# A change to a kernel

A Trainium2 kernel in raw Bass. Each change is traced through the code before it is run; then its result is given, and at the end why.

## The kernel

This version passes the check below. Parts that the changes do not touch are left out, as marked.

~~~python
from contextlib import ExitStack
import numpy as np
import concourse.bass as bass
from concourse import mybir
ALU = mybir.AluOpType
ACT = mybir.ActivationFunctionType
AXIS = mybir.AxisListType
F32 = mybir.dt.float32
F32R = mybir.dt.float32r
BF16 = mybir.dt.bfloat16
I32 = mybir.dt.int32
U8 = mybir.dt.uint8
P = 128
BATCH, TOK, D = 16, 256, 256
TT, DT = TOK // P, D // P
HEADS = 16
PAIRS, QUADS = HEADS // 2, HEADS // 4
DH0, DH1 = 64, D // HEADS
INNER = HEADS * DH0
FF = 1024
SLOT = 32
HALF = 64
# ... lines 23 to 30 stand in the diff
STREAM = {**dict.fromkeys(("columns", "mask_in"), "x"),
          **dict.fromkeys(("A", "q", "k", "v", "kc", "vc", "wo", "mask", "ln0", "x_in", "res0", "save_c"), "a"),
          **dict.fromkeys(("B", "x1T", "ks", "qs", "vs", "os", "res1"), "b"),
          **dict.fromkeys(("C", "ln1", "x2T", "qc", "res2", "value_c"), "c"),
          **dict.fromkeys(("oc", "ln2", "x3T", "h", "hd", "y", "ln3", "res3", "store"), "m")}
LN_STEPS = {"ln0": 1, "ln1": 1, "ln2": 1, "ln3": 3}
NEXT = {"a": "b", "b": "c", "c": "m"}
LAST = {"a": 1, "b": 2, "b2": 1, "c": 3, "c2": 2, "c3": 1, "m": 4, "m2": 3, "m3": 2, "m4": 1}
HOME = {"c3": "B"}
class Line:
# ... lines 41 to 47 left out
    def advance(self, jobs):
        g, pairs, steps = self.places, self.pairs, self.steps
        if g - 1 in pairs:
            steps.append(("R",) + pairs[g - 1])
        if g - BLOCKS in pairs:
            steps.append(("D",) + pairs[g - BLOCKS])
        steps.extend(jobs)
        old = pairs.get(g - LAG - 1)
        quad = old and old[1] % 2 and (old[0], old[1] // 2, old[2])
        if quad:
            steps.append(("W",) + quad)
        if g in pairs:
            steps.append(("X",) + pairs[g])
        if quad:
            steps.append(("AV",) + quad)
        self.places += 1
def schedule(present, carried):
    def step(kind, name, i=0, stream=None):
        return kind, name, i, stream or STREAM[name]
    job = lambda name, i=0, stream=None: step("J", name, i, stream)
    half = lambda name: step("H", name)
    ln = lambda name: step("LN", name)
    res = lambda name, i: step("N", name, i)
    dma = lambda what, s: ("DMA", what, s, STREAM[s])
    io = lambda name: step("IO", name)
# ... lines 73 to 75 left out
    order = [(name, 2 * q + j) for name, q in
             zip("AAABCBACBBCC", (0, 1, 2, 0, 0, 1, 3, 1, 2, 3, 2, 3)) for j in range(2)]
    first = [job("q", 0, "x"), job("k", 0, "x"), job("q", 1, "x"), job("k", 1, "x")]
    wo = [half("wo"), job("wo"), ln("ln0")]
    os = [job("os")]
    closed = "c" in present
# ... lines 82 to 110 stand in the diff
        after = {place: [x for x in jobs if x[1:3] not in (("res0", 0), ("x_in", 0), ("mask_in", 0))] for place, jobs in after.items()}
        after["A", 0] = [job("k", 1)] + after["A", 0]
        head += [res("res0", 0), io("mask_in")]
    if present == {"x"}:
        first = first[:3]
    steps += here(head)
    line = Line(steps, carried)
    for o in order:
        if STREAM[o[0]] in present:
            line.score(*step("S", *o)[1:])
            line.advance(here(after[o]))
        else:
            steps += here(after[o])
    if not closed:
        for _ in range(LAG + 1):
            line.advance([])
        steps += here(wo + os + first)
    return steps
def last_schedule(carried):
    steps = []
    job = lambda stream, name, i=0: ("J", name, i, stream)
    half = lambda stream, name: ("H", name, 0, stream)
    ln = lambda stream, name: ("LN", name, 0, stream)
    res = lambda stream, name, i: ("N", name, i, stream)
    dma = lambda stream, what, s: ("DMA", what, s, stream)
    io = lambda stream, name: ("IO", name, 0, stream)
# ... lines 137 to 195 stand in the diff
            if stream == "c3" and p == 0:
# ... lines 197 to 204 stand in the diff
              io("m3", "store"), job("m4", "h", 0), job("m4", "hd"), res("m4", "res3", 0), res("m4", "res3", 1),
              job("m4", "h", 1), job("m4", "h", 2), half("m4", "y"), job("m4", "y"), ln("m4", "ln3"), io("m4", "store")]
    return steps
class Body:
    def __init__(self, batches, before=None, base=None):
        self.batches = {s: n for s, n in batches.items() if n is not None}
        self.before = before
        self.base = base or (before.end if before else (0, 0))
        self.present = set(self.batches)
# ... lines 214 to 224 left out
    def place(self, step):
        _, name, p, stream = step
        if ("S", name, p, stream) in self.pairs:
            return self.base[0] + self.pairs.index(("S", name, p, stream))
        return self.base[0] - len(self.before.pairs) + self.before.pairs.index(("S", name, p, STREAM[name]))
    def quad(self, step):
        return self.place(step) // 2
    def pair_at(self, place):
        i = place - self.base[0]
        body = self if i >= 0 else self.before
        pair = body.pairs[i]
        return pair, body.batch(pair)
    def slot(self, step, ring):
        return self.place(step) % ring
# ... lines 239 to 251 left out
def program(nc, io):
    with ExitStack() as ctx:
        def sb(name, shape, dt=F32):
            return ctx.enter_context(nc.sbuf_tensor(name, shape, dt))
        def sem(name):
            return ctx.enter_context(nc.semaphore(name))
        wq0, wk0, wv0 = (sb(n, [P, DT, INNER]) for n in ("wq0", "wk0", "wv0"))
        wo0 = sb("wo0", [P, INNER // P, D])
        w1 = {n: sb("w_" + n, [P, DT, D]) for n in ("q", "k", "v", "o", "cq", "ck", "cv", "co")}
# ... lines 261 to 266 left out
        row = {n: sb("row_" + n, [P, D]) for n in
# ... lines 268 to 271 left out
        own = sb("own", [P, 2])
        mask_u8 = sb("mask_u8", [P, TT, TOK], U8)
        mask_a = sb("mask_a", [P, TT, TOK], BF16)
        mask_b = sb("mask_b", [P, TT, TOK], BF16)
        x_t, c_t = sb("x_t", [P, DT, TOK]), sb("c_t", [P, DT, TOK])
        q0 = sb("q0", [P, PAIRS // 2, TOK])
# ... lines 278 to 288 stand in the diff
        v_next = sb("v_next", [P, TT, D])
        ctx1 = {s: sb("ctx1_" + s, [P, DT, TOK]) for s in "BC"}
        res = {n: sb("res_" + n, [P, TT, D]) for n in ("ln0", "ln1", "ln2", "ln3")}
        x1_t, x2_t, x3_t = sb("x1_t", [P, DT, TOK]), sb("x2_t", [P, DT, TOK]), sb("x3_t", [P, DT, TOK])
        lns = ("ln0", "ln1", "ln2", "ln3")
        stats = {s: sb("stats_" + s, [P, TT, 6]) for s in lns}
# ... lines 295 to 303 left out
        two = lambda t: t[:, :].rearrange("p (a n) -> p a n", a=2)
        w_in = {n: sem("w_in_" + n) for n in ("bias0", "bias_v", "bo0", "out0", "attn1", "mlp", "small", "mask")}
        w_in0 = {n: [sem(f"w_in_{n}0_{i}") for i in range(4)] for n in "qkv"}
        x_in, m_in = sem("x_in"), sem("m_in")
        x_cols_in, c_cols_in = sem("x_cols_in"), sem("c_cols_in")
        out_done = sem("out_done")
# ... lines 310 to 316 stand in the diff
        pool_step = sem("pool_step")
        att = "ABC"
        small = len(col) - 3 + 2 + len(row) - 1 + 3
        SAVES, PARTS, SPREADS = 4, 4, 8
        scored = {s: sem("scored_" + s) for s in att}
        masked = {s: sem("masked_" + s) for s in att}
        exped = {s: sem("exped_" + s) for s in att}
        recipd = {s: sem("recipd_" + s) for s in att}
        normed = {s: sem("normed_" + s) for s in att}
        flipped = sem("flipped")
        landed = [sem(f"landed{i}") for i in range(T_RING)]
        weighed = {s: sem("weighed_" + s) for s in att}
        ctx_out = {s: sem("ctx_out_" + s) for s in att}
        filled = {n: sem("filled_" + n) for n in {**DVE_JOBS, **ACT_JOBS}}
        taken = {n: sem("taken_" + n) for n in {**DVE_JOBS, **ACT_JOBS}}
        q_high = {s: sem("q_high_" + s) for s in "BC"}
        k_high = {s: sem("k_high_" + s) for s in "BC"}
        k_saved = sem("k_saved")
        spread_k = {s: sem("spread_k_" + s) for s in "BC"}
        spread_q = {s: sem("spread_q_" + s) for s in "BC"}
        v_saved, v_loaded = sem("v_saved"), sem("v_loaded")
        k_parts = nc.dram_tensor("k_parts", (BATCH, 2, PARTS, DH1, PAIRS, TOK), F32)
        v_kept = nc.dram_tensor("v_kept", (BATCH, P, TT, D), F32)
        ln_dve = {n: sem("dve_" + n) for n in lns}
        ln_out = {n: sem("out_" + n) for n in lns}
        ln_rstd = {n: sem("rstd_" + n) for n in lns}
        res_ready = {n: sem("ready_" + n) for n in lns}
# ... lines 344 to 350 left out
        def count(b, per, n):
            return b * per + n
# ... lines 353 to 358 left out
        BIAS1 = {"qs": "q", "qc": "cq", "ks": "k", "kc": "ck"}
        def place(p):
            return 4 * (p // 4) + 2 * (p % 2) + (p // 2) % 2
        def score_bank(body, step, i):
            return ps_s[(2 * body.place(step) + i) % 4]
# ... lines 364 to 374 left out
        def _(sp):
            def load_mask(body, step):
# ... lines 377 to 380 left out
                sp.dma_start(mask_u8[:, :, :].unsqueeze(1), m_d[:, bass.ds(b, 1)]).then_inc(m_in, 16)
            def load_residual(body, step):
                b = body.batch(step)
                sp.wait_ge(taken["x1T"], count(b - 1, 1, 1))
                sp.wait_ge(res_ready["ln1"], count(b - 1, 2, 2))
                sp.dma_start(res["ln0"][:, :, :].unsqueeze(1), x_d[:, bass.ds(b, 1)]).then_inc(x_in, 16)
            def load_columns(body, step):
# ... lines 388 to 391 left out
                sp.dma_start(x_t[:, :, :].unsqueeze(1), x_cols[:, bass.ds(b, 1)]).then_inc(x_cols_in, 16)
                for n in ("k", "v", "kc", "vc"):
                    sp.wait_ge(filled[n], count(b - 1, jobs_of(n), jobs_of(n)))
                sp.dma_start(c_t[:, :, :].unsqueeze(1), c_cols[:, bass.ds(b, 1)]).then_inc(c_cols_in, 16)
            def store(body, step):
                b = body.batch(step)
                sp.wait_ge(ln_out["ln3"], count(b, 3, 3))
                sp.dma_start(o_d[:, bass.ds(b, 1)], res["ln3"][:, :, :].unsqueeze(1)).then_inc(out_done, 16)
            def save_cross(body, step):
                b = body.batch(step)
                sp.wait_ge(taken["kc"], count(b, 1, 1))
                for part in range(PARTS):
                    sp.dma_start(k_parts[bass.ds(b, 1), :, part].rearrange("b e r c t -> (r c) b e t"),
                                 k_hl[:, part % 2].unsqueeze(1)).then_inc(k_saved, 16)
                sp.wait_ge(taken["vc"], count(b, 1, 1))
                sp.dma_start(v_kept[bass.ds(b, 1)].rearrange("b p t d -> p b t d"),
                             v_next[:, :, :].unsqueeze(1)).then_inc(v_saved, 16)
            def load_values(body, step):
                b = body.batch(step)
                sp.wait_ge(v_saved, count(b, 16, 16))
                home = HOME.get(step[3], "C")
                if home == "B":
                    sp.wait_ge(weighed["B"], count(b, QUADS, QUADS))
                elif not (isinstance(b, int) and b == 0):
                    sp.wait_ge(weighed["C"], count(b - 1, QUADS, QUADS))
                sp.dma_start(v1[home][:, :, :].unsqueeze(1),
                             v_kept[bass.ds(b, 1)].rearrange("b p t d -> p b t d")).then_inc(v_loaded, 16)
            def home_free(s, b, home):
                if s != home:
                    sp.wait_ge(scored["B"], count(b, HEADS, HEADS))
                elif not (isinstance(b, int) and b == 0):
                    sp.wait_ge(scored[s], count(b - 1, HEADS, HEADS))
            def spread_keys(b):
                sp.wait_ge(taken["ks"], count(b, 1, 1))
                home_free("B", b, "B")
# ... lines 427 to 441 stand in the diff
                for part in range(PARTS):
                    if part % 2 == 0:
                        sp.wait_ge((q_high[s], taken["qs" if s == "B" else "qc"])[part // 2], count(b, 1, 1))
                    for e in range(2):
                        row = HALF * e + DH1 * part
# ... lines 447 to 460 stand in the diff
                cols = slice(i * D, (i + 1) * D)
                for w, n in ((wq0, "q"), (wk0, "k"), (wv0, "v")):
                    sp.dma_start(w[:, :, cols], wide(L0 + "W" + n)[:, :, cols]).then_inc(w_in0[n][i], 16)
                    if i == 0 and n == "q":
                        sp.dma_start(mask_u8[:, :, :], m_d[:, 0]).then_inc(m_in, 16)
                if i == 0:
                    sp.dma_start(res["ln0"][:, :, :], x_d[:, 0]).then_inc(x_in, 16)
                    sp.dma_start(row["bo0"][:, :], io[L0 + "bo"].partition_broadcast(P)).then_inc(w_in["bo0"], 16)
            sp.dma_start(h_t[:, 0:TT, :].bitcast(I32), io["mask_SxS_ik1"].rearrange("(t p) k -> p t k", p=P)
                         ).then_inc(w_in["mask"], 16)
# ... lines 471 to 476 left out
            for n in w1:
                if n in ("o", "co"):
                    by_rows = io[f"{L1}{n}_w"].rearrange("(e g q) n -> e q g n", e=2, q=HALF)
                    for e in range(2):
                        sp.dma_start(w1[n][HALF * e:HALF * (e + 1), :, :], by_rows[e]).then_inc(w_in["attn1"], 16)
                else:
                    sp.dma_start(unsorted.get(n, w1[n])[:, :, :], wide(f"{L1}{n}_w")).then_inc(w_in["attn1"], 16)
# ... lines 484 to 489 left out
            for n in sorted_bias:
                sp.wait_ge(bias_sorted, 16 * DT * len(sorted_bias))
# ... lines 492 to 498 left out
            for n, src in (("g0", L0 + "gamma"), ("b0", L0 + "beta"),
                           ("g1", L1 + "ln1_g"),
                           ("b1", L1 + "ln1_b"), ("g2", L1 + "ln2_g"), ("b2", L1 + "ln2_b"),
                           ("g3", L1 + "ln3_g"), ("b3", L1 + "ln3_b")):
                sp.dma_start(row[n][:, :], io[src].partition_broadcast(P)).then_inc(w_in["small"], 16)
            for n, src in (("o", L1 + "o_b"), ("co", L1 + "co_b"), ("l2", L1 + "lin2_b")):
                sp.dma_start(landing[n], io[src].partition_broadcast(P)).then_inc(w_in["small"], 16)
            sp.dma_start(wl1[:, :, :], wide(L1 + "lin1_w")).then_inc(w_in["mlp"], 16)
# ... lines 507 to 513 stand in the diff
                    elif step[0] == "DMA":
                        what, s, b = step[1], step[2], body.batch(step)
                        home = HOME.get(step[3], s)
                        if what == "q":
                            spread_queries(s, b, home)
# ... lines 519 to 524 left out
        def _(pe):
# ... lines 526 to 530 left out
            def product(out, lhs, rhs):
                n = len(lhs)
                for i in range(n):
                    last = nc.tensor.matmul(out, lhs[i], rhs[i], start=i == 0, stop=i == n - 1)
                return last
            def transposes(ps, src):
                for d in range(DT):
                    for t in range(TT):
                        last = nc.tensor.transpose(ps[:, d, t * P:(t + 1) * P],
                                                   src[:, t, d * P:(d + 1) * P], ident[:, :])
                return last
            def columns_out(ps, w, first, src):
                for m in range(2):
                    c = (first + m) * P
# ... lines 545 to 550 stand in the diff
                    last = product(ps[:, t, :], [src[:, d, t * P:(t + 1) * P] for d in range(n)],
                                   [w[:, d, :] for d in range(n)])
                return last
            def first_half(body, step):
                _, name, _, _ = step
                b = body.batch(step)
                ps = two(bank_of(body, step))
                wait_bank_free(body, ("J",) + step[1:])
                if name == "wo":
                    pe.wait_ge(ctx_out["A"], count(b, QUADS, QUADS))
# ... lines 561 to 563 left out
                else:
                    pe.wait_ge(taken["h"], count(b, 3, 3))
                    pe.wait_ge(taken["hd"], count(b, 1, 1))
                    tokens_out(ps, h_t, wl2, [0])
            def job(body, step):
                _, name, i, _ = step
# ... lines 570 to 572 left out
                first = isinstance(b, int) and b == 0
                ps = two(bank_of(body, step))
                if name not in ("wo", "y"):
                    wait_bank_free(body, step)
                if name in ("q", "k"):
# ... lines 578 to 584 stand in the diff
                        pe.wait_ge(w_in0["v"][i], 16)
                    last = tokens_out(ps, c_t, wv0[:, :, i * D:(i + 1) * D])
# ... lines 587 to 593 stand in the diff
                    last = tokens_out(ps, c_t, w1["cv"])
                elif name == "wo":
                    last = tokens_out(ps, k0_ctx, wo0, [1])
                elif name in ("x1T", "x2T", "x3T"):
                    ln = "ln" + str(int(name[1]) - 1)
                    pe.wait_ge(ln_out[ln], count(b, 1, 1))
# ... lines 600 to 606 stand in the diff
                elif name == "vs":
                    pe.wait_ge(taken["x1T"], count(b, 1, 1))
                    last = tokens_out(ps, x1_t, w1["v"])
                elif name in ("os", "oc"):
                    s = "B" if name == "os" else "C"
                    pe.wait_ge(ctx_out[s], count(b, QUADS, QUADS))
                    last = tokens_out(ps, ctx1[s], w1["o" if name == "os" else "co"])
                elif name in ("h", "hd"):
                    pe.wait_ge(taken["x3T"], count(b, 1, 1))
# ... lines 616 to 621 left out
            def scores(body, step):
                _, s, p, _ = step
                b = body.batch(step)
                if s == "A":
                    pe.wait_ge(taken["q"], count(b, 4, p // 2 + 1))
# ... lines 627 to 647 stand in the diff
                        last = nc.tensor.matmul(two(score_bank(body, step, e))[:, t, :], q[r, t * P:(t + 1) * P], k[r],
                                                start=True, stop=True)
                        if t == TT - 1:
                            last.then_inc(scored[s], 1)
# ... lines 652 to 662 stand in the diff
                if s == "A":
                    pe.wait_ge(taken["v"], count(b, 4, quad + 1))
                elif s == "B":
                    pe.wait_ge(taken["vs"], count(b, 1, 1))
                else:
                    pe.wait_ge(v_loaded, count(b, 16, 16))
                past = body.earlier(step, 1, lambda x: x[0] == "W")
                if past:
                    (_, s0, quad0, _), b0 = past
                    pe.wait_ge(ctx_out[s0], count(b0, QUADS, quad0 + 1))
# ... lines 673 to 694 left out
        def _(act):
# ... lines 696 to 699 left out
            def job(body, step):
                _, name, i, _ = step
                if name not in ACT_JOBS:
                    return
                b = body.batch(step)
                ps = two(bank_of(body, step))
                act.wait_ge(filled[name], count(b, jobs_of(name), i + 1))
                if name == "v":
                    nc.scalar.activation(v0[:, :, i % 2 * D:(i % 2 + 1) * D], ps, ACT.Copy).then_inc(taken[name], 1)
                    return
                if name == "vc":
                    if not (isinstance(b, int) and b == 0):
                        act.wait_ge(v_saved, count(b - 1, 16, 16))
                    nc.scalar.activation(v_next[:, :, :], ps, ACT.Copy).then_inc(taken[name], 1)
                    return
                if name in ("x1T", "x2T", "x3T"):
                    n = str(int(name[1]) - 1)
                    out = {"x1T": x1_t, "x2T": x2_t, "x3T": x3_t}[name]
                    for d in range(DT):
                        last = nc.scalar.activation(out[:, d, :], ps[:, d, :], ACT.Identity,
                                                    bias=col["b" + n][:, d:d + 1],
                                                    scale=col["g" + n][:, d:d + 1])
                    last.then_inc(taken[name], 1)
                    return
                out, bias = (k0_ctx, col["bk0"]) if name == "k" else (h_t, col["l1"])
                for m in range(2):
                    c = 2 * i + m
                    last = nc.scalar.activation(out[:, c, :], ps[:, m, :],
                                                ACT.Relu if name == "h" else ACT.Identity,
                                                bias=bias[:, c:c + 1])
                last.then_inc(taken[name], 1)
            def exps(body, step):
# ... lines 732 to 741 stand in the diff
                    last.then_inc(exped[s], 1)
            def evac_weighed(body, step):
                _, s, quad, _ = step
                b = body.batch(step)
                if s == "A":
                    act.wait_ge(weighed[s], count(b, QUADS, quad + 1))
# ... lines 748 to 754 left out
                elif quad % 2 == 0:
                    act.wait_ge(weighed[s], count(b, QUADS, quad + 1))
# ... lines 757 to 768 left out
        def _(dve):
# ... lines 770 to 772 left out
            dve.wait_ge(out_done, 16)
            nc.vector.memset(mv["ln0"][:, :, :], 0.0).then_inc(dve_const, 1)
            dve.wait_ge(ident_ready, 1)
            for f in range(2):
                last = nc.vector.tensor_reduce(
# ... lines 778 to 787 stand in the diff
                for n, bias in (("b0", "o"), ("b1", "co"), ("b2", "l2")):
                    last = nc.vector.tensor_tensor(row[n][:, :], row[n][:, :], landing[bias], ALU.add)
                last.then_inc(dve_const, 1)
                dve.wait_ge(w_in["mask"], 16)
                nc.vector.tensor_scalar(mask_b[:, :, :], h_t[:, 0:TT, :].bitcast(I32), 0.0, -BIG,
# ... lines 793 to 795 left out
            def held(value):
                return value if isinstance(value, int) else dve.to_reg(value)
            def job(body, step):
                _, name, i, _ = step
                if name == "mask":
                    b = body.batch(step)
                    dve.wait_ge(m_in, count(b, 16, 16))
                    nc.vector.tensor_scalar(mask_a[:, :, :], mask_u8[:, :, :], 0.0, -BIG,
                                            ALU.not_equal, ALU.mult).then_inc(mask_read, 1)
                if name not in DVE_JOBS:
                    return
                b = body.batch(step)
                ps = two(bank_of(body, step))
                dve.wait_ge(filled[name], count(b, jobs_of(name), i + 1))
                if name == "q":
                    bias = col["bq0"][:, 2 * i:2 * i + 2].unsqueeze(2).to_broadcast([P, DT, TOK])
                    nc.vector.tensor_tensor(q0[:, 2 * (i % 2):2 * (i % 2) + 2, :], ps, bias, ALU.add
                                            ).then_inc(taken[name], 1)
                elif name == "vs":
                    nc.vector.tensor_copy(v1["B"][:, :, :], ps).then_inc(taken[name], 1)
                elif name in BIAS1:
                    split(body, step, ps)
                elif name == "hd":
                    for m in range(2):
                        c = FF // P - 2 + m
                        last = nc.vector.tensor_scalar(h_t[:, c, :], ps[:, m, :], col["l1"][:, c:c + 1],
                                                       0.0, ALU.add, ALU.max)
                    last.then_inc(taken[name], 1)
                else:
                    residual(name, b, ps)
            def split(body, step, ps):
# ... lines 827 to 835 left out
                if past:
# ... lines 837 to 839 left out
                    dve.wait_ge(saved, count(b0, n, n))
# ... lines 841 to 849 left out
            def residual(name, b, ps):
# ... lines 851 to 854 left out
                nc.vector.tensor_tensor(y[:, :, :], ps, y[:, :, :], ALU.add).then_inc(taken[name], 1)
# ... lines 856 to 859 left out
                value = held(count(b, 2, 1))
                dve.wait_ge(dve_const, 1)
                dve.wait_ge(ln_dve[ln], value)
# ... lines 863 to 881 left out
            def extremes(body, step):
                _, s, p, _ = step
                b = body.batch(step)
                slot = body.slot(step, P_RING)
                n = body.place(step)
                if n >= P_RING:
# ... lines 888 to 903 stand in the diff
            def reciprocals(body, step):
                _, s, p, _ = step
                slot = body.slot(step, P_RING)
                dve.wait_ge(exped[s], count(body.batch(step), HEADS, 2 * p + 2))
# ... lines 908 to 919 stand in the diff
                if s == "A" or quad % 2 == 0:
                    return
                b = body.batch(step)
                o = quad // 2
                dve.wait_ge(weighed[s], count(b, QUADS, quad + 1))
                dve.wait_ge(ctx_out[s], count(b, QUADS, quad))
# ... lines 926 to 935 left out
        def _(pool):
# ... lines 937 to 942 left out
            def sort_weights():
                pool.wait_ge(w_in["attn1"], 16 * (len(w1) + 2))
# ... lines 945 to 951 left out
            def job(body, step):
                _, name, i, _ = step
                if body.present == {"x", "a"} and (name, i) == ("k", 3):
                    sort_weights()
                if name not in LN_AFTER:
                    return
                ln = LN_AFTER[name]
                b = body.batch(step)
                pool.wait_ge(ln_dve[ln], count(b, 2, 2))
                nc.gpsimd.tensor_tensor(var_eps[ln][:, :], mv[ln][:, :, 1], eps[:, :],
                                        ALU.add).then_inc(ln_rstd[ln], 1)
                pool.wait_ge(ln_rstd[ln], count(b, 2, 1))
                nc.gpsimd.tensor_tensor(rstd[ln][:, :], var_eps[ln][:, :], minus_half[:, :],
                                        ALU.pow).then_inc(ln_rstd[ln], 1)
            def next_residual(body, step):
                _, name, half, _ = step
# ... lines 968 to 982 left out
                if n == 0:
                    pool.wait_ge(x_in, count(b, 16, 16))
# ... lines 985 to 989 left out
            def normalize(body, step):
                _, s, p, _ = step
                slot = body.slot(step, P_RING)
                pool.wait_ge(recipd[s], count(body.batch(step), PAIRS, p + 1))
                for e in range(2):
                    rows = prob[:, slot, e]
                    nc.gpsimd.tensor_tensor(rows, rows, recip[:, slot, e].unsqueeze(2)
                                            .to_broadcast([P, TT, TOK]), ALU.mult).then_inc(normed[s], 1)
# ... lines 998 to 1004 left out
_OUT = (BATCH, TOK, D)
def kernel(**inputs):
    import concourse.bacc as bacc
    from concourse.bass_utils import run_bass_kernel_spmd
    nc = bacc.Bacc("TRN2", target_bir_lowering=False, num_devices=1, dynamic_dma_scratch_size=1024)
# ... lines 1010 to 1015 stand in the diff
    program(nc, io)
    return run_bass_kernel_spmd(nc, [arrays], core_ids=[0]).results[0]["out"]
~~~

## The check

Each version is built for the chip and then run in the instruction-level simulator with its race detector on. The run must end, and the outputs must be finite and agree with the reference within bounds. A version can fail by a data race, a semaphore race, a deadlock, NaN or inf, wrong values, a read of memory that it has not written, or a refusal by the build. The simulator fills memory that was never written with NaN and refuses most reads of bytes that still belong to an earlier tile. The race detector takes semaphore waits and drains, with what follows from them, as order. Queue order serves between TensorE's matmuls and transposes, except in the row-tile case below; on another engine it does not order a compute instruction's write after an earlier compute instruction's read, whatever the distance. It also counts as data races, when nothing orders them, two engines on one PSUM bank and 32-partition quadrant, reads included; two matmuls from different row tiles of one tiling mode into one bank and quadrant; and two Pool instructions in which different Q7 cores both read or both write the same 16 partitions, the cores being counted from each operand's start partition. A wait on an engine's compute instruction covers its earlier compute instructions. Most reads of SBUF or PSUM bytes last written under another tensor's name are refused, padding included.

## Change 1, to the kernel above

~~~diff
--- before.py
+++ after.py
@@ -23,8 +23,8 @@
 EPS = 1e-5
 BIG = 2.0 ** 127
 SCALE = {"A": DH0 ** -0.5, "B": DH1 ** -0.5, "C": DH1 ** -0.5}
-P_RING, B_RING, T_RING = 3, 2, 4
-LAG, BLOCKS = 3, 2
+P_RING, B_RING, T_RING = 3, 2, 2
+LAG, BLOCKS = 4, 2
 DVE_JOBS = {"q": 4, "kc": 1, "wo": 1,
             "qs": 1, "ks": 1, "vs": 1, "os": 1, "qc": 1, "oc": 1, "hd": 1, "y": 1}
 ACT_JOBS = {"k": 4, "v": 4, "vc": 1, "x1T": 1, "x2T": 1, "x3T": 1, "h": 3}
@@ -82,29 +82,29 @@
     late = [job("os", 0, "c")] * bool(carried)
     head = [dma("k", "C"), job("x1T"), job("mask")]
     after = {
-        ("A", 0): late + [dma("k", "B"), job("ks"), dma("q", "B")],
-        ("A", 1): [job("qs"), ln("ln1"), job("v", 0)],
-        ("A", 2): [job("x2T"), job("q", 2), job("qc"), io("value_c")],
-        ("A", 3): [job("k", 2), dma("q", "C"), job("v", 1)],
-        ("A", 4): [job("oc"), job("vs")],
-        ("A", 5): [ln("ln2")],
-        ("B", 0): [job("x3T"), job("v", 2)],
-        ("B", 1): [res("res3", 0), res("res3", 1), job("h", 0)],
-        ("C", 0): [job("hd")],
-        ("C", 1): [job("h", 1), job("q", 3), res("res2", 0), res("res2", 1)],
-        ("B", 2): [],
+        ("A", 0): [job("ks")],
+        ("A", 1): late + [job("qs"), dma("k", "B")],
+        ("A", 2): [job("v", 0), ln("ln1"), job("q", 2), dma("q", "B")],
+        ("A", 3): [job("x2T"), job("k", 2), job("v", 1)],
+        ("A", 4): [job("qc"), job("vs")],
+        ("A", 5): [job("oc"), dma("q", "C")],
+        ("B", 0): [ln("ln2"), io("value_c")],
+        ("B", 1): [job("x3T"), job("v", 2), res("res3", 0), res("res3", 1)],
+        ("C", 0): [job("h", 0)],
+        ("C", 1): [job("hd"), job("q", 3), res("res2", 0), res("res2", 1)],
+        ("B", 2): [job("h", 1)],
         ("B", 3): [res("res1", 0), job("k", 3), job("h", 2)],
         ("A", 6): [half("y"), res("res1", 1)],
-        ("A", 7): [io("x_in")],
-        ("C", 2): [job("y")],
-        ("C", 3): [io("mask_in"), job("kc"), res("res0", 0)],
-        ("B", 4): [job("v", 3), io("save_c"), io("store"), job("vc")],
-        ("B", 5): [io("columns"), ln("ln3")],
-        ("B", 6): [half("wo")] * closed,
-        ("B", 7): [job("wo")] * closed,
-        ("C", 4): [job("k", 0, "x")] * closed,
-        ("C", 5): [job("q", 0, "x")] * closed,
-        ("C", 6): [job("q", 1, "x"), ln("ln0")] * closed,
+        ("A", 7): [],
+        ("C", 2): [job("y"), io("x_in")],
+        ("C", 3): [io("mask_in"), job("kc")],
+        ("B", 4): [job("v", 3), job("vc"), res("res0", 0)],
+        ("B", 5): [io("columns"), io("save_c"), ln("ln3")],
+        ("B", 6): [],
+        ("B", 7): [half("wo")] * closed + [io("store")],
+        ("C", 4): [job("wo")] * closed,
+        ("C", 5): [job("k", 0, "x")] * closed,
+        ("C", 6): [job("q", 0, "x"), job("q", 1, "x"), ln("ln0")] * closed,
         ("C", 7): [job("k", 1, "x")] * closed,
     }
     if present == {"x", "a"}:
@@ -137,59 +137,59 @@
     steps += [dma("c", "k", "C"), job("b", "x1T"), job("a", "mask")]
     places = [
         ("A", "a", [
-            [job("c", "os"), job("b", "ks"), dma("b", "k", "B"), ln("c", "ln1")],
-            [job("b", "qs"), dma("b", "q", "B")],
-            [job("c", "x2T"), job("c", "qc"), dma("c", "q", "C"), job("a", "v", 0)],
-            [job("a", "k", 2), job("a", "q", 2)],
-            [job("m", "oc"), job("b", "vs")],
-            [io("c", "value_c"), ln("m", "ln2"), job("a", "k", 3), job("a", "q", 3)],
-            [job("m", "x3T"), job("a", "v", 1), job("a", "v", 2), res("m", "res3", 0)],
-            [job("m", "h", 0), res("m", "res3", 1)]]),
+            [job("b", "ks")],
+            [job("c", "os"), job("b", "qs"), dma("b", "k", "B")],
+            [dma("b", "q", "B"), ln("c", "ln1"), job("a", "v", 0), job("a", "q", 2)],
+            [job("c", "x2T"), job("a", "k", 2)],
+            [job("c", "qc"), job("b", "vs")],
+            [job("m", "oc"), dma("c", "q", "C"), job("a", "k", 3), job("a", "q", 3)],
+            [io("c", "value_c"), ln("m", "ln2"), job("a", "v", 1)],
+            [job("m", "x3T"), job("a", "v", 2), res("m", "res3", 0), res("m", "res3", 1)]]),
         ("B", "b", [
-            [job("a", "v", 3), res("c", "res2", 0)],
-            [job("m", "h", 1), res("c", "res2", 1)],
+            [job("m", "h", 0), res("c", "res2", 0)],
+            [job("a", "v", 3), job("m", "h", 1), res("c", "res2", 1)],
             [job("a", "kc"), res("b", "res1", 0)],
-            [job("m", "hd"), res("b", "res1", 1), io("a", "x_in")],
+            [job("m", "hd"), res("b", "res1", 1)],
+            [job("a", "vc"), io("a", "x_in")],
             [res("a", "res0", 0), half("a", "wo"), job("a", "wo")],
-            [ln("a", "ln0"), job("a", "vc")],
-            [io("a", "save_c"), job("b2", "x1T"), job("m", "h", 2)],
-            [job("b2", "ks"), job("b2", "qs")]]),
+            [io("a", "save_c"), ln("a", "ln0"), job("m", "h", 2)],
+            [job("b2", "x1T")]]),
         ("C", "c", [
-            [dma("b2", "k", "B"), dma("b2", "q", "B")],
-            [half("m", "y")],
-            [job("m", "y")],
+            [half("m", "y"), job("b2", "ks")],
+            [job("b2", "qs"), dma("b2", "k", "B")],
+            [job("m", "y"), dma("b2", "q", "B")],
             [],
-            [job("b", "os"), job("b2", "vs")],
-            [ln("c2", "ln1"), ln("m", "ln3")],
-            [io("m", "store"), job("c2", "x2T")],
-            [job("c2", "qc"), dma("c2", "k", "C")]]),
+            [],
+            [job("b", "os"), job("b2", "vs"), ln("m", "ln3")],
+            [ln("c2", "ln1"), io("m", "store")],
+            [job("c2", "x2T"), dma("c2", "k", "C")]]),
         ("B", "b2", [
+            [job("c2", "qc")],
             [dma("c2", "q", "C")],
             [],
             [],
             [],
             [job("m2", "oc"), io("c2", "value_c")],
             [ln("m2", "ln2")],
-            [job("m2", "x3T"), res("m2", "res3", 0)],
-            [dma("c3", "k", "C"), res("m2", "res3", 1), res("c2", "res2", 0)]]),
+            [job("m2", "x3T"), res("m2", "res3", 0), res("m2", "res3", 1)]]),
         ("C", "c2", [
+            [job("m2", "h", 0), dma("c3", "k", "C"), res("c2", "res2", 0)],
             [res("c2", "res2", 1)],
             [job("m2", "hd"), res("b2", "res1", 0)],
             [res("b2", "res1", 1)],
-            [job("m2", "h", 0)],
+            [job("m2", "h", 1)],
             [job("b2", "os")],
             [ln("c3", "ln1")],
-            [job("c3", "x2T"), job("c3", "qc"), io("c3", "value_c")],
-            [dma("c3", "q", "C"), job("m2", "h", 1)]]),
+            [job("c3", "x2T"), job("c3", "qc"), dma("c3", "q", "C"), io("c3", "value_c")]]),
         ("C", "c3", [
             [],
             [],
             [ln("m2", "ln3")],
             [io("m2", "store")],
+            [],
             [job("m3", "oc")],
             [ln("m3", "ln2")],
-            [job("m3", "x3T"), res("m3", "res3", 0)],
-            [job("m3", "h", 0), res("m3", "res3", 1)]])]
+            [job("m3", "x3T"), res("m3", "res3", 0), res("m3", "res3", 1)]])]
     line = Line(steps, carried)
     for name, stream, jobs in places:
         for p in range(PAIRS):
@@ -197,8 +197,9 @@
                 steps += [job("m2", "h", 2), half("m2", "y"), job("m2", "y")]
             line.score(name, p, stream)
             line.advance(jobs[p])
-    line.advance([job("m3", "h", 1), res("c3", "res2", 0)])
-    line.advance([job("m3", "h", 2), res("c3", "res2", 1)])
+    line.advance([job("m3", "h", 0), res("c3", "res2", 0)])
+    line.advance([job("m3", "h", 1), res("c3", "res2", 1)])
+    line.advance([job("m3", "h", 2)])
     line.advance([job("m3", "hd")])
     line.advance([])
     steps += [job("m4", "oc"), half("m3", "y"), ln("m4", "ln2"), job("m3", "y"), job("m4", "x3T"), ln("m3", "ln3"),
@@ -278,11 +279,11 @@
         k0_ctx = sb("k0_ctx", [P, PAIRS, TOK])
         v0 = sb("v0", [P, TT, INNER // 2])
         prob = sb("prob", [P, P_RING, 2, TT, TOK])
-        blocks = sb("blocks", [P, B_RING, 4, 2 * TT * TT * SLOT])
-        prob_b = sb("prob_b", [P, T_RING, 4, 2 * TT * TT * SLOT])
+        blocks = sb("blocks", [P, B_RING, 4, 2, 2 * TT * TT * SLOT])
+        prob_b = sb("prob_b", [P, T_RING, 4, 2, 2 * TT * TT * SLOT])
         ext, sums, recip = (sb(n, [P, P_RING, 2, TT]) for n in ("ext", "sums", "recip"))
         k_hl, q_hl = sb("k_hl", [P, 2, DT, TOK]), sb("q_hl", [P, 2, DT, TOK])
-        k4 = {s: sb("k4_" + s, [P, 2, PAIRS, TOK], F32R) for s in "BC"}
+        k4 = {s: sb("k4_" + s, [P, PAIRS, TOK], F32R) for s in "BC"}
         q4 = {s: sb("q4_" + s, [P, PAIRS, TOK], F32R) for s in "BC"}
         h_t = sb("h_t", [P, FF // P, TOK])
         v1 = {s: sb("v1_" + s, [P, TT, D]) for s in "BC"}
@@ -310,7 +311,6 @@
         ident_ready = sem("ident_ready")
         dve_const = sem("dve_const")
         own_ready = sem("own_ready")
-        halves_cleared = sem("halves_cleared")
         w_sorted, bias_sorted = sem("w_sorted"), sem("bias_sorted")
         mask_read = sem("mask_read")
         mask_b_ready = sem("mask_b_ready")
@@ -427,15 +427,13 @@
                 for part in range(PARTS):
                     for e in range(2):
                         row = HALF * e + DH1 * part
-                        sp.dma_start(k4["B"][row:row + DH1, e].bitcast(F32), k_hl[:, part % 2, e]
+                        sp.dma_start(k4["B"][row:row + DH1].bitcast(F32), k_hl[:, part % 2, e]
                                      ).then_inc(spread_k["B"], 16)
             def load_keys(b, home):
                 sp.wait_ge(k_saved, count(b, 16 * SAVES, 16 * SAVES))
                 home_free("C", b, home)
-                for e in range(2):
-                    sp.dma_start(k4[home][HALF * e:HALF * (e + 1), e].bitcast(F32),
-                                 k_parts[bass.ds(b, 1)].rearrange("b e a r c t -> e (b a r) c t")[e]
-                                 ).then_inc(spread_k["C"], 16)
+                sp.dma_start(k4[home][:, :, :].bitcast(F32),
+                             k_parts[bass.ds(b, 1)].rearrange("b e a r c t -> (b e a r) c t")).then_inc(spread_k["C"], 16)
             def spread_queries(s, b, home):
                 parts = q_hl if s == "B" else k_hl
                 home_free(s, b, home)
@@ -447,14 +445,15 @@
                         sp.dma_start(q4[home][row:row + DH1].bitcast(F32), parts[:, part // 2, e]
                                      ).then_inc(spread_q[s], 16)
             def exchange(body, step):
-                n = body.place(step)
-                sp.wait_ge(flipped, n + 1)
-                if n >= T_RING:
-                    (_, s0, p0, _), b0 = body.pair_at(n - T_RING)
+                quad = body.quad(step)
+                sp.wait_ge(flipped, 2 * quad + 2)
+                if quad >= T_RING:
+                    (_, s0, p0, _), b0 = body.pair_at(2 * (quad - T_RING))
                     sp.wait_ge(weighed[s0], count(b0, QUADS, p0 // 2 + 1))
                 for q in range(4):
-                    sp.dma_start(prob_b[:, n % T_RING, q, :], blocks[q * SLOT:(q + 1) * SLOT, n % B_RING]
-                                 ).then_inc(landed[n % T_RING], 16)
+                    sp.dma_start(prob_b[:, quad % T_RING, q].rearrange("p j x -> p (j x)"),
+                                 blocks[q * SLOT:(q + 1) * SLOT, quad % B_RING].rearrange("r g j x -> r g (j x)")
+                                 ).then_inc(landed[quad % T_RING], 64 // 4)
             sp.dma_start(x_t[:, :, :], x_cols[:, 0]).then_inc(x_cols_in, 16)
             sp.dma_start(c_t[:, :, :], c_cols[:, 0]).then_inc(c_cols_in, 16)
             for i in range(4):
@@ -507,7 +506,7 @@
             sp.dma_start(wl2[:, :, :], wide(L1 + "lin2_w")).then_inc(w_in["mlp"], 16)
             for body in bodies():
                 for step in body.steps:
-                    if step[0] == "D":
+                    if step[0] == "D" and step[2] % 2:
                         exchange(body, step)
                     elif step[0] == "IO":
                         {"mask_in": load_mask, "x_in": load_residual, "columns": load_columns, "store": store, "save_c": save_cross, "value_c": load_values}[step[1]](body, step)
@@ -545,6 +544,13 @@
                     last = product(ps[:, m, :], [w[:, d, c:c + P] for d in range(DT)],
                                    [src[:, d, :] for d in range(DT)])
                 return last
+            def keys_out(ps, w, first, src):
+                for m in range(2):
+                    c = (first + m) * P
+                    last = product(ps[:, m, :].rearrange("p (k g r) -> p k g r", k=TT, r=SLOT),
+                                   [w[:, d, c:c + P] for d in range(DT)],
+                                   [src[:, d, :].rearrange("p (k r g) -> p k g r", k=TT, r=SLOT) for d in range(DT)])
+                return last
             def tokens_out(ps, src, w, only=range(TT)):
                 n = src.shape[1]
                 for t in only:
@@ -578,7 +584,10 @@
                     pe.wait_ge(x_cols_in if name == "q" else c_cols_in, count(b, 16, 16))
                     if first:
                         pe.wait_ge(w_in0[name][i], 16)
-                    last = columns_out(ps, wq0 if name == "q" else wk0, 2 * i, x_t if name == "q" else c_t)
+                    if name == "q":
+                        last = columns_out(ps, wq0, 2 * i, x_t)
+                    else:
+                        last = keys_out(ps, wk0, 2 * i, c_t)
                 elif name == "v":
                     pe.wait_ge(c_cols_in, count(b, 16, 16))
                     if first:
@@ -587,7 +596,7 @@
                 elif name == "kc":
                     if first:
                         pe.wait_ge(w_sorted, len(unsorted))
-                    last = columns_out(ps, w1["ck"], 0, c_t)
+                    last = keys_out(ps, w1["ck"], 0, c_t)
                 elif name == "vc":
                     if first:
                         pe.wait_ge(w_in["attn1"], 16 * (len(w1) + 2))
@@ -600,7 +609,7 @@
                     last = transposes(ps, res[ln])
                 elif name in ("qs", "ks"):
                     pe.wait_ge(taken["x1T"], count(b, 1, 1))
-                    last = columns_out(ps, w1[BIAS1[name]], 0, x1_t)
+                    last = (keys_out if name == "ks" else columns_out)(ps, w1[BIAS1[name]], 0, x1_t)
                 elif name == "qc":
                     pe.wait_ge(taken["x2T"], count(b, 1, 1))
                     last = columns_out(ps, w1["cq"], 0, x2_t)
@@ -627,21 +636,15 @@
                     pe.wait_ge(taken["k"], count(b, 4, p // 2 + 1))
                     q, k = q0[:, p % 4, :], k0_ctx[:, p, :]
                 else:
-                    pe.wait_ge(halves_cleared, 1)
-                    n = 16 * SPREADS if s == "B" else 32
+                    n = 16 * SPREADS if s == "B" else 16
                     pe.wait_ge(spread_k[s], count(b, n, n))
                     pe.wait_ge(spread_q[s], count(b, 16 * SPREADS, 16 * SPREADS))
                     home = HOME.get(step[3], s)
-                    q, k = q4[home][:, place(p), :], k4[home][:, :, place(p), :]
+                    q, k = q4[home][:, place(p), :], k4[home][:, place(p), :]
                 past = body.earlier(step, 2, lambda x: x[0] == "S")
                 if past:
                     (_, s0, p0, _), b0 = past
                     pe.wait_ge(masked[s0], count(b0, HEADS, 2 * p0 + 2))
-                if s != "A":
-                    for t in range(TT):
-                        nc.tensor.matmul(two(score_bank(body, step, t)), q[:, t * P:(t + 1) * P], k,
-                                         start=True, stop=True).then_inc(scored[s], 1)
-                    return
                 for t in range(TT):
                     for e in range(2):
                         r = slice(HALF * e, HALF * (e + 1))
@@ -652,11 +655,10 @@
             def weigh(body, step):
                 _, s, quad, _ = step
                 b = body.batch(step)
-                first = body.place(("S", s, 2 * quad, step[3]))
-                for n in (first, first + 1):
-                    pe.wait_ge(landed[n % T_RING], 64 * (n // T_RING + 1))
-                by_query = [prob_b[:, n % T_RING].rearrange("p q (e t k r) -> p e k t q r", e=2, t=TT, k=TT)
-                            for n in (first, first + 1)]
+                n = body.quad(("S", s, 2 * quad, step[3]))
+                pe.wait_ge(landed[n % T_RING], 64 * (n // T_RING + 1))
+                by_query = [prob_b[:, n % T_RING, :, j].rearrange("p q (e t k r) -> p e k t q r", e=2, t=TT, k=TT)
+                            for j in range(2)]
                 def weighted(out, w, j, e, kt, **tile):
                     return nc.tensor.matmul(out.rearrange("p (t q r) -> p t q r", t=TT, r=SLOT), w,
                                             by_query[j][:, e, kt], start=kt == 0, stop=kt == TT - 1, **tile)
@@ -732,10 +734,9 @@
                 _, s, p, _ = step
                 b = body.batch(step)
                 slot = body.slot(step, P_RING)
-                for i in range(2):
-                    act.wait_ge(masked[s], count(b, HEADS, 2 * p + i + 1))
-                    for j in range(2):
-                        e, t = (i, j) if s == "A" else (j, i)
+                for e in range(2):
+                    act.wait_ge(masked[s], count(b, HEADS, 2 * p + e + 1))
+                    for t in range(TT):
                         tile = prob[:, slot, e, t, :]
                         last = nc.scalar.activation(tile, tile, ACT.Exp, bias=ext[:, slot, e, t:t + 1],
                                                     scale=-1.0, accum_out=sums[:, slot, e, t:t + 1])
@@ -778,10 +779,6 @@
                     own[:, f:f + 1], ident[:, :].rearrange("p (j f r) -> p f j r", f=2, r=DH1)[:, f],
                     AXIS.XY, ALU.add)
             last.then_inc(own_ready, 1)
-            for s in "BC":
-                for e in range(2):
-                    last = nc.vector.memset(k4[s][HALF * e:HALF * (e + 1), 1 - e].bitcast(F32), 0.0)
-            last.then_inc(halves_cleared, 1)
             dve.wait_ge(w_in["bias0"], 32)
             def constants_of_layer1():
                 dve.wait_ge(w_in["small"], 16 * small)
@@ -888,16 +885,15 @@
                     dve.wait_ge(flipped, n - P_RING + 1)
                 if s == "A" and p == 0:
                     dve.wait_ge(mask_read, count(b, 1, 1))
-                for i in range(2):
-                    value = held(count(b, HEADS, 2 * p + i + 1))
+                for e in range(2):
+                    value = held(count(b, HEADS, 2 * p + e + 1))
                     dve.wait_ge(dve_const, 1)
                     dve.wait_ge(scored[s], value)
-                    for j in range(2):
-                        e, t = (i, j) if s == "A" else (j, i)
+                    for t in range(TT):
                         mask = {"A": mask_a[:, t, :], "B": mask_b[:, t, :],
                                 "C": zero[:, :].to_broadcast([P, TOK])}[s]
                         last = nc.vector.tensor_tensor_reduce(
-                            out=prob[:, slot, e, t, :], in0=two(score_bank(body, step, i))[:, j, :], in1=mask,
+                            out=prob[:, slot, e, t, :], in0=two(score_bank(body, step, e))[:, t, :], in1=mask,
                             scale=-SCALE[s], scalar=BIG, op0=ALU.add, op1=ALU.min,
                             accum_out=ext[:, slot, e, t:t + 1])
                     last.then_inc(masked[s], 1)
@@ -908,12 +904,12 @@
                 nc.vector.reciprocal(recip[:, slot], sums[:, slot]).then_inc(recipd[s], 1)
             def turn_blocks(body, step):
                 _, s, p, _ = step
-                n = body.place(step)
+                quad = body.quad(step)
                 dve.wait_ge(normed[s], count(body.batch(step), HEADS, 2 * p + 2))
-                if n >= B_RING:
-                    dve.wait_ge(landed[(n - B_RING) % T_RING], 64 * ((n - B_RING) // T_RING + 1))
-                src = prob[:, body.slot(step, P_RING)].rearrange("p e t (k r g) -> p (e t k) g r", k=TT, r=SLOT)
-                out = blocks[:, n % B_RING].rearrange("p g (m q) -> p m g q", q=SLOT)
+                if quad >= B_RING and p % 2 == 0:
+                    dve.wait_ge(landed[(quad - B_RING) % T_RING], 64 * ((quad - B_RING) // T_RING + 1))
+                src = prob[:, body.slot(step, P_RING)].rearrange("p e t (k g r) -> p (e t k) g r", k=TT, r=SLOT)
+                out = blocks[:, quad % B_RING, :, p % 2].rearrange("p g (m q) -> p m g q", q=SLOT)
                 nc.vector.transpose(out, src).then_inc(flipped, 1)
             def evac_weighed(body, step):
                 _, s, quad, _ = step
@@ -1010,6 +1006,9 @@
     arrays = {n: np.ascontiguousarray(a) for n, a in inputs.items() if n != "ctx_1024"}
     for n, a in (("x_cols", inputs["x"]), ("ctx_cols", inputs["ctx_1024"])):
         arrays[n] = np.ascontiguousarray(np.swapaxes(np.asarray(a), 1, 2))
+    for n in ("mask_BxSxS2_bf0", "mask_SxS_ik1"):
+        a = arrays[n].reshape(*arrays[n].shape[:-1], TT, SLOT, P // SLOT)
+        arrays[n] = np.ascontiguousarray(np.swapaxes(a, -1, -2)).reshape(arrays[n].shape)
     io = {n: nc.dram_tensor(n, a.shape, mybir.dt.from_np(a.dtype), kind="ExternalInput").ap()
           for n, a in arrays.items()}
     io["out"] = nc.dram_tensor("out", _OUT, F32, kind="ExternalOutput").ap()
~~~

### Trace

**Step 1. Hunks in order.**
- Constants: `T_RING` 4 to 2, `LAG` 3 to 4.
- `schedule`: the `after` table is re-dealt.
- `last_schedule`: the places are re-dealt and one more closing `advance` is added.
- Buffers: `blocks` and `prob_b` gain a pair axis; `k4` loses its e axis.
- `halves_cleared`, its memsets and its wait go.
- SP: `spread_keys` drops the e index, `load_keys` becomes one DMA, `exchange` runs once per quad.
- PE: `keys_out` serves k, kc and ks; B and C scores take the two-row-half loop; `weigh` waits once per quad.
- ACT and DVE: bank index is e for all streams; `turn_blocks` works by quad and reads `(k g r)`.
- Host: both masks have their last axis permuted.

**Step 2. Space.** `blocks` goes from 2·4·256·4 = 8 KiB to 16 KiB. `prob_b` stays at 16 KiB. Each of two `k4` falls from 16 to 8 KiB. The net is 8 KiB less per partition.

**Step 3. Key order.** Does every user agree on where a key sits? `keys_out` writes position (k,g,r) from token 128k+4r+g, through `"p (k r g) -> p k g r"`. The host reshapes the mask to (2,32,4) and swaps, so position (k,g,r) also holds token 128k+4r+g. `turn_blocks` reads `(k g r)`, so after the 32×32 transpose row r of group g is token 4r+g. The exchange walks r then g into partitions 0..127, giving partition 4r+g. Values remain in token order, so the permutation cancels at that rearrange.

**Step 4. Scores of B and C.** Rows 64e..64e+63 of `q4` and `k4` hold four parts of 16, and the other half was formerly multiplied by zeros. The loop now contracts only `r`, so the cleared halves are not needed and nothing else waits on `halves_cleared`. Bank is (2·place+e)%4, so the two row tiles never share a bank: banks 0 and 2 always take e=0, banks 1 and 3 always e=1. The PSUM page's row-tile collision is thus avoided. `scored` rises once per e at t=1, two per pair; `extremes` waits 2p+e+1 and reads bank e. The counts match.

**Step 5. `load_keys`.** One DMA adds 16 and the wait is `else 16`. The source order (b e a r) puts row 64e+16a+r, as the two old DMAs did.

**Step 6. Exchange rings.** For quad Q, `flipped` must reach 2Q+2; quads occupy places 2Q and 2Q+1 because `order` emits both j together. Four DMAs of 16 give 64 on `landed[Q % 2]`. Quad 0 meets 64, quad 1 meets 64 on the other semaphore, quad 2 meets 128 on `landed[0]`. Quad 2 waits for `weighed` of quad 0 before refilling. The even pair's turn waits for `landed` of Q-2 before rewriting `blocks`; the odd pair follows on DVE after that wait. No slot is reused early.

**Step 7. LAG in the full body.** `old = pairs.get(g - LAG - 1)` puts the weighing of odd place o at g = o+5, after the jobs of that g. Carried B quad 3 (place -5) is weighed at g=0, and the carried `os` now stands at A1. Carried C quad 3 (place -1) is at g=4, and `oc` stands at A5. A quad 3 (places 12, 13) is at g=18, and `half("wo")` stands at B7, g=19. `value_c` at g=6 follows g=4. These fit. How `Line` translates carried pairs is in left-out lines.

**Step 8. `v0` in the full body.** `v0` has INNER//2 columns, and ACT writes `v0[:, :, i % 2 * D:...]`; job v 2 therefore overwrites quad 0's values and v 3 overwrites quad 1's. The ACT job waits only for `filled[name]`, so protection comes from PE having weighed first in its program order. A quad 0 is weighed at g=6, v 2 is at B1, g=7. A quad 1 is weighed at g=8, v 3 is at B4, g=16. That holds.

**Step 9. Does it hold when streams are missing?** The body with `present == {"x", "a"}` exists: the printed code tests for it twice. There, `if STREAM[o[0]] in present` scores only A; other entries go through `steps += here(after[o])` with no place. So A0..A5 are g=0..5, then jobs of B0, B1, C0, C1, B2, B3, then A6 and A7 at g=6 and 7, then jobs of C2 onward, then five closing advances from g=8.
- Before: with LAG 3, A quad 0 was weighed at g=5 and v 2 followed at B0; quad 1 at g=7 and v 3 followed at B4.
- After: quad 0 is weighed at g=6, inside A6, but v 2 at B1 was issued before A6. Quad 1 is weighed at g=8, in the closing advances, but v 3 at B4 was issued before them.

The printed special case for `{"x", "a"}` removes `res0`, `x_in` and `mask_in` only; it leaves the v jobs in place.

**Step 10. What order exists for these two?** Quad 0: PE waits `taken["v"]` at 1 in `weigh`, but S(A,6) waits `taken["k"]` at 4 first, and k 3 (B3) follows v 2 on ACT. A wait on ACT's instruction covers its earlier ones, so v 2's write is ordered before the weighing: quad 0 is multiplied by quad 2's values, which is wrong data.

Quad 1: `weigh` waits `taken["v"]` at 2, already met by v 1. It waits `landed[1]` at 64, from pairs A2 and A3, whose exps precede v 3 on ACT. It waits `ctx_out["A"]` at 1, from ACT's evacuation at g=6, also before v 3. Between v 3 and this weighing PE issues only vc. Its bank wait is in left-out lines; kc and v 3 come just before it, so with at least two job banks in turn it need not wait on v 3. Nothing printed orders ACT's write of `v0` columns 256..511 against PE's read of them. Engines run in parallel unless a semaphore joins them, as the Trainium skill's architecture overview says, so this is an unordered write and read of SBUF.

**Step 11. Remaining places.** In `last_schedule`, each stream's list has eight entries. Quads 0 and 1 of A are weighed at g=6 and 8; v 2 is at g=7 and v 3 at g=9, so the fault is absent there. The closing advances are five, equal to LAG+1. In `{"x","a","b"}`, B0 and B1 are real places, so v 2 at g=7 follows g=6 and v 3 at g=12 follows g=8.

**Step 12. Weighing.** The layout, rings and key permutation hold. The early body issues v 2 and v 3 before the weighings they must follow. The race detector should stop on `v0` between ACT's v 3 copy and PE's quad 1 matmuls during the run. The wrong values from quad 0 would appear only at the final comparison. The forecast is a data race, with wrong values as the runner-up.

Verdict before the run: it fails with a data race (chance of passing: 5 in 100).

### Result

The version failed with a data race.

~~~text
RaceCondition: Single-core race (core 0)
WRITE(v0) without proper synchronization with prior op READ(v0) which is PE instruction #97, but this WRITE is only synchronized with PE instructions through #92.
Prior Instruction I-2362 :  PE Matmult wait:S[ctx_out_A]>=1 out=[dt.float32@ps_av_set:[[512, 64], [1, 256]]] in=[dt.float32@prob_b_set+2048:[[4096, 128], [64, 2], [512, 4], [1, 32]], dt.float32@v0_set+256:[[1024, 128], [1, 64]]] start_tensor_calc=True stop_tensor_calc=False tile_size=(128, 64) tile_position=(0, 0) 
Current Instruction I-10244 : ACT Activation wait:S[filled_v]>=4 out=[dt.float32@v0_set+256:[[1024, 128], [512, 2], [1, 256]]] in=[dt.float32@ps_g0_set:[[512, 128], [1, 512]], 0, 1, 0] func=ActivationFunctionType.Copy  update:S[taken_v]++1
~~~

## Trying a fix

Steps 9 and 10 found it. `filled_v>=4` marks v 3; the read at `v0_set+256`, PE #97, is quad 1's weighing, beyond the covered #92. In the `{"x", "a"}` body v 2 must follow quad 0's weighing and v 3 quad 1's.

~~~diff
--- before.py
+++ after.py
@@ -109,5 +109,6 @@
     }
     if present == {"x", "a"}:
-        after = {place: [x for x in jobs if x[1:3] not in (("res0", 0), ("x_in", 0), ("mask_in", 0))] for place, jobs in after.items()}
+        after = {place: [x for x in jobs if x[1:3] not in (("res0", 0), ("x_in", 0), ("mask_in", 0), ("v", 2), ("v", 3))] for place, jobs in after.items()}
+        after["A", 7] = after["A", 7] + [job("v", 2)]
         after["A", 0] = [job("k", 1)] + after["A", 0]
         head += [res("res0", 0), io("mask_in")]
@@ -123,6 +124,6 @@
             steps += here(after[o])
     if not closed:
-        for _ in range(LAG + 1):
-            line.advance([])
+        for i in range(LAG + 1):
+            line.advance([job("v", 3)] * (present == {"x", "a"} and i == 1))
         steps += here(wo + os + first)
     return steps
~~~

v 2 now stands at g=7 and v 3 at g=9, after the weighings at g=6 and g=8 and before those at g=10 and g=12, so each `filled` wait covers the old reads. `load_columns` likely waits for v 3 ahead of the last exchange, but v 3 needs only exchanges issued earlier, so no cycle is seen. The left-out bank rules and a fault elsewhere in the re-dealt places remain risks. Chance of passing: 77 in 100.

The patched version passed the check.

The run confirms that the two placements clear the race and leave no failure the check reports; the patched version was not run on a chip. It cures the fault by moving the refills behind their reads, with no wait added. Given up: in the `{"x", "a"}` body v 2 and v 3 are issued later, and so, likely, is the `c_t` load, which waits on `filled["v"]`; the batch that it counts comes from left-out lines. No run tested the v 2 placement alone.

## Why change 1 failed

The rule that a wait on an engine's compute instruction covers its earlier compute instructions comes from the check's text; quad 1's weighing came later on PE than v 3's matmuls, so `filled_v>=4` did not cover it. With `LAG` 3 the weighing of quad 1 fell at g=7, inside A7, before B4; that place protected the same copy.

A chip would be harmed too (not run): the architecture page says engines are joined only by semaphores, and quad 0's values are overwritten by v 2 before their weighing, whatever the timing.

The trace in hindsight. The forecast before the first run was right, and steps 9 and 10 decided it.

Step 10's remark on vc's bank wait rested on left-out lines; the race report bears out that no such wait orders the pair. Step 7 left the handling of carried pairs in `Line` open; the pass of the patched version supports it for this schedule.

The second fault, quad 0 multiplied by quad 2's values, never showed in a run, since the race stopped the check first; the patched version removes it by placing v 2 at A7. The key permutation, rings and bank choice stand unchanged in the patched version, which passed.

To carry over. When a pipeline lag grows, recount for every reduced schedule, not just the full one, whether each job that refills a reused buffer is still ordered, by its place or by a wait, after the delayed step that reads the old contents; places that are skipped there do not advance the pipeline.
